# A change to a kernel

A Trainium2 kernel in raw Bass. Each change is traced through the code before it is run; then its result is given, and at the end why.

## The inputs

From the reference program:

~~~python
kernel_name = 'mk_xattn_ffn_d2_seqx_r8_3f48c3'
~~~

The reference program's inputs, by name, type and shape:

~~~text
x: float32 [16, 64, 512]
ctx_4096: float32 [16, 64, 512]
L0_ffn_U1: float32 [512, 128]
L0_ffn_V1: float32 [128, 2752]
L0_ffn_U2: float32 [1376, 128]
L0_ffn_V2: float32 [128, 512]
L0_ffn_b1: float32 [2752]
L0_ffn_b2: float32 [512]
L1_xattn_Wq: float32 [1536, 512]
L1_xattn_Wk: float32 [384, 512]
L1_xattn_Wv: float32 [384, 512]
L1_xattn_Wo: float32 [512, 1536]
L1_ffn_gate_w: float32 [16, 512]
L1_ffn_bias: float32 [16]
L1_ffn_Wg: float32 [16, 256, 512]
L1_ffn_Wu: float32 [16, 256, 512]
L1_ffn_Wd: float32 [16, 512, 256]
L1_ffn_Sg: float32 [256, 512]
L1_ffn_Su: float32 [256, 512]
L1_ffn_Sd: float32 [512, 256]
~~~

## The kernel

This version passes the check below. Parts that the changes do not touch are left out, as marked.

~~~python
from contextlib import ExitStack
import concourse.bass as bass
from concourse import mybir
F32 = mybir.dt.float32
I32 = mybir.dt.int32
U32 = mybir.dt.uint32
ALU = mybir.AluOpType
ACT = mybir.ActivationFunctionType
AX_X = mybir.AxisListType.X
P = 128
QD = 32
B, S, D = 16, 64, 512
T = B * S
J = T // P
KC = D // P
DH = 8
RANK, INTER = 128, 1376
NF = -(-INTER // P)
LASTF = INTER - (NF - 1) * P
G, HG, HD = 4, 4, 96
NQT = G * 3
E, I, TOPK = 16, 256, 4
EW = (KC + I // P) * D
COLS = (48, 48, 48, 48, E, E)
COL0 = (0, 48, 96, 144, 192, 208)
TW = 224
TILES = T * TOPK // P + E - 1
RING = 4
EARLY = 4
EPS = 1e-5
SCALE = float(HD) ** -0.5
def build(nc, x_d, ctx_d, ctxT_d, cst_d, u1_d, v1_d, u2_d, v2_d, b1_d, b2_d,
          wq_d, wk_d, wv_d, wo_d, gw_d, gb_d, we_d, ws_d, free_d, out_d):
    slot_d = nc.dram_tensor("slot_rows", ((P + 1) * P, D), F32, kind="Internal").ap()
    quads_d = slot_d.rearrange("(c a j) (b e) -> c b j a e", a=4, j=QD, b=4)
    prob_d = nc.dram_tensor("probabilities", (2, P, D), F32, kind="Internal").ap()
    pquad_d = prob_d.rearrange("n (a j) (b e) -> n b j a e", a=4, b=4)
    id_d = nc.dram_tensor("slots", (P, 2 * P), F32, kind="Internal").ap()
    with ExitStack() as stack:
        def sb(name, shape, dt=F32):
            return stack.enter_context(nc.sbuf_tensor(name, shape, dt))
        def sem(name):
            return stack.enter_context(nc.semaphore(name))
        xr = sb("xr", [P, J, D])
# ... lines 45 to 47 left out
        r3 = sb("r3", [P, 6144])
        r4 = sb("r4", [P, 3072])
        rq = sb("rq", [P, 8192])
        kv = sb("kv", [P, 14336])
# ... lines 52 to 61 left out
        landed = cst[:, c0 + 153:c0 + 154]
# ... lines 63 to 69 left out
        v1 = r3[:, 512:512 + 2 * INTER]
        u2 = r3[:, 3264:3264 + NF * RANK].rearrange("p (c r) -> p c r", c=NF)
        v2 = r3[:, 4672:5184]
        b2 = r3[:, 5184:5696]
        b1 = r3[:, 5696:5696 + 2 * NF]
        wo = r3[:, 0:6144].rearrange("p (m d) -> p m d", m=NQT)
        ek = r4[:, 0:1024].rearrange("p (n d) -> p n d", n=2)
        eq = r4[:, 1024:2048].rearrange("p (n d) -> p n d", n=2)
        ekT = r4[:, 2048:3072].rearrange("p (n c) -> p n c", n=2)
        oT = r4[:, 0:3072].rearrange("p (n m t) -> p n m t", n=2, m=NQT)
        qT = rq[:, :].rearrange("p (n b h s) -> p n b h s", n=2, b=4, h=G * HG)
        hs = rq[:, 0:1024].rearrange("p (n t) -> p n t", n=2)
        ha = rq[:, 1024:2048].rearrange("p (n t) -> p n t", n=2)
# ... lines 83 to 86 left out
        wk = rq[:, 4096:4096 + KC * G * HD].rearrange("p (k m) -> p k m", k=KC)
        wv = rq[:, 5632:5632 + KC * G * HD].rearrange("p (k m) -> p k m", k=KC)
        kT = kv[:, 0:8192].rearrange("p (g b s) -> p g b s", g=G, b=B)
        v = kv[:, 8192:14336].rearrange("p (b c) -> p b c", b=B)
        ering = kv[:, 0:RING * EW]
# ... lines 92 to 94 left out
        xrow = rq[:, 0:1024].rearrange("p (n d) -> p n d", n=2)
        xT = rq[:, 1024:2048].rearrange("p (n c) -> p n c", n=2)
# ... lines 97 to 138 left out
        head = sb("head", [P, 8], I32)
# ... lines 140 to 145 left out
        ps = stack.enter_context(nc.psum_tensor("ps", [P, 8, 512], F32))
# ... lines 147 to 151 left out
        s_wk = sem("wk_loaded")
        s_wv = sem("wv_loaded")
        s_ct = [sem(f"ctxT_loaded{h}") for h in range(J // 2)]
        s_ffw = sem("ffn_weights_loaded")
        s_small = sem("gate_weights_loaded")
        s_wq = sem("wq_loaded")
        s_wo = sem("wo_loaded")
        s_ws = sem("shared_weights_loaded")
        s_ms = sem("memsets_done")
        s_idz = sem("slots_freed")
        s_pad = sem("free_rows_zeroed")
        chain_v = sem("vector_chain")
        chain_p = sem("pool_chain")
# ... lines 165 to 171 left out
        s_trc = sem("transposes_copied")
# ... lines 173 to 179 left out
        s_pr = sem("kv_projection_done")
        s_prc = sem("kv_projection_copied")
# ... lines 182 to 190 left out
        s_q = sem("q_done")
# ... lines 192 to 224 left out
        s_x4 = sem("x4_done")
        s_wdma = [sem(f"expert_weights_dma{i}") for i in range(2)]
        s_w = sem("expert_weights_ready")
        s_giw = sem("pool_waits_passed")
        s_gx = [sem(f"rows_loaded{i}") for i in range(2)]
        s_txc = sem("rows_transposed")
        s_eg = sem("expert_gate_up_done")
# ... lines 232 to 239 left out
        s_out = sem("output_started")
        ctx_units = []
# ... lines 242 to 244 left out
        lat_units = []
        for h in range(2):
            lat_units.append([("k", t, h, 1) for t in range(3)] + [("v", j, 1) for j in range(4 * h, 4 * h + 4)])
        prog = []
        fill = list(ctx_units)
        def unit():
            return ("kv", fill.pop(0))
# ... lines 252 to 288 left out
                    prog.append(("ln_t", *beside[i - 1]))
            prog += [("f_z", h, NF - 1), ("f_oz", h)]
            if h == 0:
                prog.append(("f_in", 1))
            for j in (range(1), range(4, 8))[h]:
                prog.append(("f_out", j))
        for i, u in enumerate(lat_units[0]):
            if i < 4:
                prog.append(("ln_stat", 2, 4 + i))
            prog.append(("kv", u))
            if i < 4:
                prog.append(("ln_z", 2, 4 + i))
            if 1 <= i < 5:
                prog.append(("ln_t", 2, 3 + i))
        for i, u in enumerate(lat_units[1]):
            prog.append(("kv", u))
            if i in (1, 3, 5, 6):
                prog.append(("q", 0, (1, 3, 5, 6).index(i)))
        NU = 2 * B
        tail_of = ((10, 1, "ln_z"), (11, 2, "ln_t"), (12, 1, "gate"), (13, 1, "place"))
        WAY = [((7, 0, "op0"), (9, 0, "op1"), (9, 1, "ln_stat")) + tail_of,
               ((7, 0, "op0"), (8, 0, "op1"), (9, 1, "ln_stat")) + tail_of,
               ((6, 0, "op0"), (7, 0, "op1"), (7, 1, "ln_stat"), (8, 1, "ln_z"), (9, 2, "ln_t"), (9, 1, "gate"),
                (10, 1, "place"))]
        def way(n, place):
            here = [(what, 3, j) if what[:3] == "ln_" else (what, j)
                    for j in range(J) for off, at, what in WAY[(j >= 4) + (j >= 5)] if at == place and n == 4 * j + off]
            prog.extend(sorted(here, key=lambda step: step[0] != "ln_z"))
        BESIDE = {25: (0,), 28: (1,), 29: (2,)}
        since = len(prog)
        for n in range(NU + 1):
            if n < NU:
                prog.append(("s", n))
            prog += [("gate_v", step[1]) for step in prog[since:] if step[0] == "gate"]
            since = len(prog)
            for j in BESIDE.get(n, ()):
                prog.append(("sh_gu", j))
            if n < NU:
                prog.append(("pn", n))
            q, r = n // 8, n % 8
            if q < 3 and r % 2 == 0:
                prog.append(("q", q + 1, r // 2))
# ... lines 331 to 344 left out
        def order(kinds):
            return {step: i for i, step in enumerate(p for p in prog if p[0] in kinds)}
        TRN = order(("a_t", "ln_t", "gate", "place", "count"))
        KVN = order(("kv",))
        LNN = order(("ln_z",))
        STN = order(("a_stat", "ln_stat"))
        block = stack.enter_context(nc.Block())
        def halves(unit):
            return slice(S * unit[-1], S * unit[-1] + S)
        def load_block(eng, block_of, par, landed):
            for b in range(4):
                eng.dma_start(xrow[b * QD:(b + 1) * QD, par, :].rearrange("p (a e) -> p a e", a=4),
                              quads_d[bass.ds(block_of, 1), b, :, :, :].rearrange("x j a e -> (x j) a e")).then_inc(landed, 16)
        def shared_down(j):
            return ps[:, (6 if j < J - 2 else 4) + j % 2, :]
        @block.sync
        def _(sp):
            sp.dma_start(crow[:, 0, :], ctx_d[0:P, :]).then_inc(s_c[0], 16)
            sp.dma_start(cst[:, 0:2 * P], cst_d[:, 0:2 * P]).then_inc(s_cst, 16)
            for j in range(J):
                if j:
                    sp.dma_start(crow[:, j, :], ctx_d[j * P:(j + 1) * P, :]).then_inc(s_c[j], 16)
                sp.dma_start(xr[:, j, :], x_d[j * P:(j + 1) * P, :]).then_inc(s_x[j], 16)
                if j in (2, 4):
                    h = j // 2 + 1
# ... lines 370 to 391 left out
            sp.wait_ge(s_ncm, J)
            sp.wait_ge(s_pr, len(ctx_units))
            sp.dma_start(wq, wq_d.rearrange("p (k m) -> p k m", k=KC)).then_inc(s_wq, 16)
            sp.wait_ge(s_fo, J)
            sp.wait_ge(s_xb, J)
            sp.wait_ge(s_act, 2 * NF)
            sp.dma_start(wo, wo_d.rearrange("p (m d) -> p m d", m=NQT)).then_inc(s_wo, 16)
            for n in range(NU):
                sp.wait_ge(s_pn, n + 1)
                sp.dma_start(prob_d[n % 2], prob[:, n % 2, :, :, :].rearrange("p b u i -> p (b u i)")).then_inc(s_pst[n % 2], 16)
                if n:
                    sp.wait_ge(s_ptv, n)
                sp.wait_ge(s_pst[n % 2], 16 * (n // 2 + 1))
                for b in range(4):
                    sp.dma_start(pquad[b * QD:(b + 1) * QD, :].rearrange("p (a e) -> p a e", a=4),
                                 pquad_d[n % 2, b, :, :, :]).then_inc(s_pld, 16)
                if n == 22:
                    sp.wait_ge(s_q, 4 * G)
                    sp.dma_start(wsh, ws_d).then_inc(s_ws, 16)
            sp.wait_ge(s_tabl, 1)
            sp.wait_ge(s_o, NU)
            loads = sp.value_load(head[0:1, 2:3], min_val=TOPK, max_val=E)
            first = sp.value_load(head[0:1, 0:1], min_val=0, max_val=E - 1)
            sp.dma_start(ering[:, 0:EW], we_d[bass.ds(first, 1), :, :].rearrange("a p n -> (a p) n")).then_inc(s_wdma[0], 16)
            sp.wait_ge(s_tab, 1)
            for k in range(TOPK):
                sp.wait_ge(s_zs[k], 16 * J)
            for i in range(2):
                block_of = sp.value_load(tab[0:1, i:i + 1], min_val=0, max_val=P)
                load_block(sp, block_of, i, s_gx[i])
            sp.wait_ge(s_wdma[0], 16)
            sp.sem_inc(s_w, 1)
            second = sp.value_load(head[0:1, 1:2], min_val=0, max_val=E - 1)
            sp.dma_start(ering[:, EW:2 * EW], we_d[bass.ds(second, 1), :, :].rearrange("a p n -> (a p) n")).then_inc(s_wdma[1], 16)
            sp.wait_ge(s_wdma[1], 16)
            sp.sem_inc(s_w, 1)
            for j in range(J - 3, J):
                sp.wait_ge(s_x4, j + 1)
                sp.dma_start(out_d[j * P:(j + 1) * P, :], xr[:, j, :]).then_inc(s_out, 16)
            sp.wait_ge(s_tab, 1)
            with sp.Fori(2, loads) as o:
                expert = sp.value_load(tab[0:1, bass.ds(o + COL0[4], 1)], min_val=0, max_val=E - 1)
                free = sp.value_load(tab[0:1, bass.ds(o + COL0[5], 1)], min_val=0, max_val=TILES)
                at = sp.value_load(ringi[0:1, bass.ds(o, 1)], min_val=0, max_val=(RING - 1) * EW)
                sp.wait_ge(s_ed, free + 1)
                sp.dma_start(ering[:, bass.ds(at, EW)],
                             we_d[bass.ds(expert, 1), :, :].rearrange("a p n -> (a p) n")).then_inc(s_wdma[1], 16)
                sp.wait_ge(s_wdma[1], 16 * o)
                sp.sem_inc(s_w, 1)
        @block.gpsimd
        def _(pool):
            def link(ins, n=[0]):
                n[0] += 1
                ins.then_inc(chain_p, 1)
                pool.wait_ge(chain_p, n[0])
# ... lines 447 to 452 left out
            def root(col):
                stats[0] += 1
                pool.wait_ge(s_stat, stats[0])
                link(pool.tensor_scalar(ve[:, col:col + 1], mv[:, col, 1:2], EPS, None, ALU.add))
                pool.tensor_tensor(rstd[:, col:col + 1], ve[:, col:col + 1], half[:, :], ALU.pow).then_inc(s_rstd, 1)
            def place_ids(j):
                for k in range(TOPK):
                    if j:
                        pool.wait_ge(s_sc[k], 16 * j)
                    pool.indirect_dma_start(
                        out=id_d.rearrange("a (b c) -> (a b) c", c=2),
                        out_offset=bass.IndirectOffsetOnAxis(ap=sloti[:, j, k:k + 1], axis=0),
                        in_=tokw[:, j, k, :], in_offset=None).then_inc(s_sc[k], 16)
# ... lines 466 to 521 left out
            def rows_before(i):
                return pool.value_load(tab[0:1, bass.ds(i + COL0[3], 1)], min_val=16, max_val=8 * TILES + 16)
# ... lines 524 to 529 left out
            for i in range(4):
                add_rows(tail + i, i % 2, rows_before(tail + i))
            pool.wait_ge(s_ys[0], 8 * tail + 32)
            pool.wait_ge(s_ys[1], 8 * tail + 32)
        @block.scalar
        def _(act):
            for h in range(2):
                act.dma_start(ctxT[:, :, h * 256:(h + 1) * 256], ctxT_d[:, :, h * 256:(h + 1) * 256]).then_inc(s_ct[h], 16)
                if h == 0:
                    act.dma_start(wv, wv_d.rearrange("p (k m) -> p k m", k=KC)).then_inc(s_wv, 16)
            act.dma_start(wk, wk_d.rearrange("p (k m) -> p k m", k=KC)).then_inc(s_wk, 16)
            act.wait_ge(s_ms, 2)
            act.activation(ssum[:, 0, :], zero[:, 0:4], ACT.Exp)
            def copied(step, dst):
                n = TRN[step]
                act.wait_ge(s_tr, n + 1)
                act.copy(dst, ps[:, n % 2, :] if len(dst.shape) == 2 else
                         ps[:, n % 2, :].rearrange("p (k t) -> p k t", k=KC)).then_inc(s_trc, 1)
            def out_rows(j):
                act.wait_ge(s_x4, j + 1)
                act.dma_start(out_d[j * P:(j + 1) * P, :], xr[:, j, :]).then_inc(s_out, 16)
            for step in prog:
                kind = step[0]
                if kind == "a_prep":
                    j = step[1]
                    act.wait_ge(s_c[j], 16)
                    act.wait_ge(s_ncm, j + 1)
                    if j >= 2:
                        act.wait_ge(s_tr, TRN[("a_t", j - 2)] + 1)
                    act.activation(ek[:, j % 2, :], crow[:, j, :], ACT.Exp, bias=ncm[:, j:j + 1],
                                   accum_out=ksum[:, j:j + 1]).then_inc(s_ek, 1)
# ... lines 561 to 572 left out
                    copied(step, ekT[:, j % 2, :])
                elif kind == "ln_t":
                    copied(step, zT[:, :, step[2] * P:(step[2] + 1) * P])
                elif kind == "kv":
                    unit = step[1]
                    n = KVN[step]
                    bank = ps[:, 6 + n % 2, :]
                    act.wait_ge(s_pr, n + 1)
                    if unit[0] == "k":
                        _, t, h, _ = unit
                        bs = slice(8 * h, 8 * h + 8)
                        act.copy(kT[0:HD, t, bs, halves(unit)],
                                 bank[0:HD, :].rearrange("p (b s) -> p b s", b=8))
                        act.copy(kT[32 * t:32 * t + 32, 3, bs, halves(unit)],
                                 bank[HD:P, :].rearrange("p (b s) -> p b s", b=8)).then_inc(s_prc, 1)
                    else:
                        j = unit[1]
                        act.copy(v[halves(unit), 2 * j, :], bank[0:S, 0:G * HD])
                        act.copy(v[halves(unit), 2 * j + 1, :], bank[S:P, 0:G * HD]).then_inc(s_prc, 1)
                elif kind == "f_in":
                    h = step[1]
# ... lines 594 to 628 left out
                elif kind == "gate":
# ... lines 630 to 632 left out
                    if j:
                        act.wait_ge(s_mk, j)
                    act.activation(gsc[:, 0, :], ps[:, n % 2, 0:E], ACT.Exp, scale=-1.0).then_inc(s_trc, 1)
                elif kind in ("place", "count"):
                    n = TRN[step]
                    act.wait_ge(s_tr, n + 1)
                    if kind == "count":
                        act.copy(nE, ps[:, n % 2, 0:E]).then_inc(s_trc, 1)
                    else:
                        if step[1]:
                            act.wait_ge(s_sl, step[1])
                        act.copy(pos[:, :], ps[:, n % 2, 0:E]).then_inc(s_trc, 1)
                elif kind == "sh_gu":
                    j = step[1]
# ... lines 647 to 659 left out
                    j = step[1]
                    act.wait_ge(s_ht, j + 1)
                    act.copy(zgT[:, j % 2, :], ps[:, 2 + j % 2, 0:I]).then_inc(s_htc, 1)
                elif kind == "tables":
                    act.wait_ge(s_tabt, 1)
                    act.copy(tab[:, :], ps[0:1, 1, 0:TW]).then_inc(s_tab, 1)
                elif kind == "sh_d" and step[1] >= 3:
                    out_rows(step[1] - 3)
            def z_copy(i, par):
                act.wait_ge(s_tz, i + 1)
                act.copy(zgT[:, par, :], ps[:, 2 + par, 0:I]).then_inc(s_tzc, 1)
            def silu(i, par):
                act.wait_ge(s_eg, i + 1)
                act.activation(sg[:, par, :], ps[:, 4 + par, 0:I], ACT.Silu).then_inc(s_esil, 1)
            def x_load(i, par):
                block_of = act.value_load(tab[0:1, bass.ds(i, 1)], min_val=0, max_val=P)
                act.wait_ge(s_txc, i - 1)
                load_block(act, block_of, par, s_gx[par])
            act.wait_ge(s_tabl, 1)
            act.wait_ge(s_tab, 1)
            tail = act.value_load(head[0:1, 4:5], min_val=28, max_val=TILES - 3)
            def act_step(i, par, more=True):
                z_copy(i - 1, 1 - par)
                if more:
                    x_load(i + 3, 1 - par)
                silu(i, par)
# ... lines 686 to 708 left out
        def _(dve):
            count = [0]
            def link(ins):
                count[0] += 1
                ins.then_inc(chain_v, 1)
                dve.wait_ge(chain_v, count[0])
            def probs(n):
                dve.wait_ge(s_p, n + 1)
                link(dve.reciprocal(srs[:, n % 4, :], ssum[:, n % 4, :]))
                dve.tensor_tensor(prob[:, n % 2, :, :, :], prob[:, n % 2, :, :, :],
                                  srs[:, n % 4, :].rearrange("p (b u i) -> p b u i", b=1, i=1).to_broadcast((P, 4, 4, QD)),
                                  ALU.mult).then_inc(s_pn, 1)
            def pick(row, j, to):
                link(dve.tensor_tensor(ohs[:, :, :], onehot[:, j, :, :],
                                       row.rearrange("p (a e) -> p a e", a=1).to_broadcast((P, TOPK, E)), ALU.mult))
                link(dve.tensor_reduce(to, ohs[:, :, :], AX_X, ALU.add))
# ... lines 725 to 728 left out
            def chosen(to, row, op, key, values):
                link(dve.scalar_tensor_tensor(hit, row, key, values, op, ALU.mult))
                return dve.tensor_reduce(to, hit, AX_X, ALU.add)
            def route_loads():
# ... lines 733 to 749 left out
                link(dve.tensor_scalar(tf[:, 4:5], tf[:, 5:6], 2.0, -4.0, ALU.mult, ALU.add))
                dve.tensor_copy(head[:, 0:5], tf[:, 0:5]).then_inc(s_tabl, 1)
            def route_columns():
                behind = tf[:, 6:7]
# ... lines 754 to 763 left out
                link(chosen(cols[:, 2:3], iota16, ALU.is_equal, order, ringo))
                link(chosen(cols[:, 3:4], startT, ALU.is_equal, part, used))
                link(dve.tensor_tensor(cols[:, 3:4], cols[:, 3:4], behind, ALU.max))
                link(dve.tensor_scalar(cols[:, 3:4], cols[:, 3:4], 16.0, landed, ALU.mult, ALU.add))
                link(chosen(cols[:, 4:5], ordx, ALU.is_equal, part, ue))
                chosen(cols[:, 5:6], ordx, ALU.is_equal, part4, eu).then_inc(s_tabc, 1)
            def stat(col, src):
                link(dve.bn_stats(st[:, col % 2, :], src))
                dve.bn_aggr(mv[:, col, :], st[:, col % 2, :]).then_inc(s_stat, 1)
            for step in prog:
                kind = step[0]
                if kind == "a_stat":
                    j = step[1]
# ... lines 777 to 916 left out
                elif kind == "place":
                    j = step[1]
                    dve.wait_ge(s_trc, TRN[step] + 1)
                    dve.wait_ge(s_mk, j + 1)
                    link(dve.tensor_tensor(slot[:, :], pos[:, :], iota16c, ALU.add))
# ... lines 922 to 930 left out
                    j = step[1]
                    dve.wait_ge(s_hsil, j + 1)
                    dve.tensor_tensor(zs[:, j, :], ps[:, 4 + j % 2, I:2 * I], sg[:, j % 2, :],
                                      ALU.mult).then_inc(s_hz, 1)
                elif kind == "sh_d":
                    j = step[1]
                    dve.wait_ge(s_hd, j + 1)
                    dve.wait_ge(s_x3, j + 1)
                    dve.tensor_tensor(xr[:, j, :], shared_down(j), xr[:, j, :], ALU.add).then_inc(s_x4, 1)
            def turn(i, par):
                dve.wait_ge(s_gx[par], i * 32 + (64 if par == 0 else 32))
                if not isinstance(i, int) or i >= 2:
                    dve.wait_ge(s_eg, i - 1)
                dve.transpose(xT[:, par, :].rearrange("p (k a j) -> p a k j", k=KC, a=4),
                              xrow[:, par, :].rearrange("p (a k i) -> p a k i", a=4, k=KC)).then_inc(s_txc, 1)
            def mul(i, par):
                dve.wait_ge(s_esil, i + 1)
                dve.tensor_tensor(zg[:, par, :], ps[:, 4 + par, I:2 * I], sg[:, par, :], ALU.mult).then_inc(s_ez, 1)
            def column(i):
                return dve.value_load(tab[0:1, bass.ds(i, 1)], min_val=0, max_val=P)
            def y_copy(i, par):
                col = column(i)
                dve.wait_ge(s_ed, i + 2)
                if not isinstance(i, int) or i >= 2:
                    dve.wait_ge(s_ys[par], i * 8 if par == 0 else i * 8 - 8)
                dve.tensor_scalar(yrow[:, par, :], ps[:, 6 + par, :], wts[:, bass.ds(col, 1)], None,
                                  ALU.mult).then_inc(s_yc, 1)
            dve.wait_ge(s_tabl, 1)
            tail = dve.value_load(head[0:1, 4:5], min_val=28, max_val=TILES - 3)
            turn(0, 0)
            turn(1, 1)
            for i in range(3):
                mul(i, i % 2)
                if i < 2:
                    turn(i + 2, i % 2)
            dve.wait_ge(s_ids, 1)
            y_copy(0, 0)
            turn(4, 0)
            y_copy(1, 1)
            mul(3, 1)
            with dve.Fori(4, tail + 2, 2) as n:
                for i, par in ((n, 0), (n + 1, 1)):
                    turn(i + 1, 1 - par)
                    y_copy(i - 2, par)
                    mul(i, par)
            turn(tail + 3, 1)
            for i in range(2):
                y_copy(tail + i, i)
                mul(tail + 2 + i, i)
            for i in range(2):
                y_copy(tail + 2 + i, i)
        @block.tensor
        def _(pe):
            pe.wait_ge(s_cst, 16)
            def tbank(step):
                n = TRN[step]
                if n >= 2:
                    pe.wait_ge(s_trc, n - 1)
                return ps[:, n % 2, :]
            def transposes(bank, src, n):
                for c in range(n):
                    mm = pe.transpose(bank[:, c * P:(c + 1) * P], src[:, c * P:(c + 1) * P], ident)
                return mm
            def normed(layer, j):
                pe.wait_ge(s_trc, TRN[("ln_t", layer, j)] + 1)
            def dense(out, lhs, rhs, n):
                for k in range(n):
                    mm = pe.matmul(out, lhs(k), rhs(k), start=(k == 0), stop=(k == n - 1))
                return mm
            for step in prog:
# ... lines 1001 to 1005 left out
                elif kind == "a_kvs":
                    j = step[1]
                    pe.wait_ge(s_trc, TRN[("a_t", j)] + 1)
                    pe.wait_ge(s_ct[j // 2], 16)
                    if j >= 2:
                        pe.wait_ge(s_kvm, j - 1)
                    dense(ps[:, 2 + j % 2, 0:P], lambda k: ekT[:, j % 2, k * P:(k + 1) * P],
                          lambda k: ctxT[:, k, j * P:(j + 1) * P], KC).then_inc(s_kvs, 1)
                elif kind == "a_out":
                    j = step[1]
# ... lines 1016 to 1020 left out
                    pe.matmul(ps[:, 5, :], blk8, eq[:, j % 2, :], start=True, stop=True).then_inc(s_a, 1)
                elif kind == "kv":
                    unit = step[1]
                    n = KVN[step]
                    lat = unit[-1]
                    src = zT if lat else ctxT
                    js = range(4 * unit[2], 4 * unit[2] + 4) if unit[0] == "k" else (unit[1],)
                    if n >= 2:
                        pe.wait_ge(s_prc, n - 1)
                    if n == len(ctx_units):
                        pe.wait_ge(s_x2, J)
                    if lat:
                        for j in js:
                            normed(2, j)
                    else:
                        for j in js[::2]:
                            pe.wait_ge(s_ct[j // 2], 16)
                    if unit[0] == "k":
                        pe.wait_ge(s_wk, 16)
                        t, h = unit[1:3]
                        dense(ps[:, 6 + n % 2, :], lambda k: wk[:, k, t * P:(t + 1) * P],
                              lambda k: src[:, k, h * 512:(h + 1) * 512], KC).then_inc(s_pr, 1)
                    else:
                        pe.wait_ge(s_wv, 16)
                        j = unit[1]
                        dense(ps[:, 6 + n % 2, 0:G * HD], lambda k: src[:, k, j * P:(j + 1) * P],
                              lambda k: wv[:, k, :], KC).then_inc(s_pr, 1)
                elif kind == "ln_t":
                    n = LNN[("ln_z", *step[1:])]
                    pe.wait_ge(s_z, n + 1)
                    transposes(tbank(step), zrow[:, n % 2, :], KC).then_inc(s_tr, 1)
                elif kind == "f_in":
                    h = step[1]
                    for j in range(4 * h, 4 * h + 4):
                        normed(1, j)
                    if h == 0:
                        pe.wait_ge(s_ffw, 6 * 16)
                        pe.wait_ge(s_prc, len(ctx_units))
                    else:
                        pe.wait_ge(s_ptc, 1)
# ... lines 1061 to 1108 left out
                                   lambda k: zT[:, k, 256 * q:256 * q + 256], KC)
                    mm.then_inc(s_q, 1)
                elif kind == "s":
                    n = step[1]
                    b, hf = divmod(n, 2)
                    q = b // 4
                    if n == 0:
                        pe.wait_ge(s_prc, len(ctx_units) + 14)
                    pe.wait_ge(s_qca, 4 * q + 2 * hf + 2)
                    pe.wait_ge(s_qcv, 4 * q + 2 * hf + 2)
                    if n >= 2:
                        pe.wait_ge(s_p, n - 1)
                    for u in range(4):
                        g = 2 * hf + u // 2
# ... lines 1123 to 1137 left out
                    mm.then_inc(s_o, 1)
                elif kind in ("op0", "op1"):
                    j = step[1]
                    pe.wait_ge(s_oc, 4 * j + (3 if kind == "op0" else 4))
                    if kind == "op0":
                        if j == 0:
                            pe.wait_ge(s_wo, 16)
                        else:
                            pe.wait_ge(s_x3, j)
                    for m in range(NQT // 2 * int(kind[2]), NQT // 2 * (int(kind[2]) + 1)):
                        mm = pe.matmul(ps[:, 7, :], oT[:, j % 2, m, :], wo[:, m, :], start=(m == 0), stop=(m == NQT - 1))
                    if kind == "op1":
                        mm.then_inc(s_op, 1)
                elif kind == "gate":
                    j = step[1]
                    normed(3, j)
# ... lines 1154 to 1156 left out
                elif kind == "place":
# ... lines 1158 to 1163 left out
                    pe.matmul(bank[:, 0:E], tri, mask[:, j, :], start=True, stop=False)
                    pe.matmul(bank[:, 0:E], ones, mcum[:, j, :], start=False, stop=True).then_inc(s_tr, 1)
                elif kind == "count":
                    pe.wait_ge(s_mk, J)
                    pe.matmul(tbank(step)[:, 0:E], ones, mcum[:, J, :], start=True, stop=True).then_inc(s_tr, 1)
                elif kind == "sh_gu":
# ... lines 1170 to 1179 left out
                    dense(ps[:, 4 + j % 2, :], lambda k: zT[:, k, j * P:(j + 1) * P],
                          lambda k: wsh[:, k * D:(k + 1) * D], KC).then_inc(s_hg, 1)
                elif kind == "sh_t":
                    j = step[1]
# ... lines 1184 to 1189 left out
                elif kind == "tables":
                    pe.wait_ge(s_tabc, 1)
                    pe.wait_ge(s_trc, len(TRN))
                    for c in range(6):
                        mm = pe.matmul(ps[0:1, 1, COL0[c]:COL0[c] + COLS[c]], cols[:, c:c + 1], ident[:, 0:COLS[c]],
                                       start=True, stop=True)
                    mm.then_inc(s_tabt, 1)
                elif kind == "sh_d" and step[1] < J - 1:
                    j = step[1]
                    pe.wait_ge(s_htc, j + 1)
                    if j == 0:
                        pe.wait_ge(s_oc, NU)
                        pe.wait_ge(s_x3, J)
                    if 2 <= j < J - 2:
                        pe.wait_ge(s_x4, j - 1)
                    dense(shared_down(j), lambda c: zgT[:, j % 2, c * P:(c + 1) * P],
                          lambda c: wsh[:, (KC + c) * D:(KC + c + 1) * D], I // P).then_inc(s_hd, 1)
            def last_down():
                j = J - 1
                pe.wait_ge(s_htc, j + 1)
                dense(shared_down(j), lambda c: zgT[:, j % 2, c * P:(c + 1) * P],
                      lambda c: wsh[:, (KC + c) * D:(KC + c + 1) * D], I // P).then_inc(s_hd, 1)
            def up(sem, value):
                if not isinstance(value, int) or value > 0:
                    pe.wait_ge(sem, value)
            def slot_of(i):
                return pe.value_load(tab[0:1, bass.ds(i + 96, 1)], min_val=0, max_val=(RING - 1) * EW)
            def load_of(i):
                return pe.value_load(tab[0:1, bass.ds(i + 48, 1)], min_val=1, max_val=E)
            def gate_up(i, par, load, at):
                pe.wait_ge(s_w, load)
                pe.wait_ge(s_txc, i + 1)
                up(s_ez, i - 1)
                dense(ps[:, 4 + par, :], lambda k: xT[:, par, k * P:(k + 1) * P],
                      lambda k: ering[:, bass.ds(at + k * D, D)], KC).then_inc(s_eg, 1)
            def act_in(i, par, copied):
                pe.wait_ge(s_ez, i + 1)
                up(s_tzc, copied)
                transposes(ps[:, 2 + par, :], zg[:, par, :], I // P).then_inc(s_tz, 1)
            def down(i, par, copied, at):
                pe.wait_ge(s_tzc, i + 1)
                up(s_yc, copied)
                dense(ps[:, 6 + par, :], lambda c: zgT[:, par, c * P:(c + 1) * P],
                      lambda c: ering[:, bass.ds(at + (KC + c) * D, D)], I // P).then_inc(s_ed, 1)
            pe.wait_ge(s_tabl, 1)
            pe.wait_ge(s_tab, 1)
            first = load_of(0), slot_of(0)
            last_down()
            def pe_step(i, par, copied=None):
                old = slot_of(i - 2)
                load, at = load_of(i), slot_of(i)
                down(i - 2, par, i - 3 if copied is None else copied, old)
                act_in(i - 1, 1 - par, i - 2)
                gate_up(i, par, load, at)
            pe.wait_ge(s_trc, len(TRN))
            pe.wait_ge(s_x4, J)
            pe.sem_inc(s_ed, 1)
            gate_up(0, 0, *first)
            load, at = load_of(1), slot_of(1)
            gate_up(1, 1, load, at)
            act_in(0, 0, 0)
            load, at = load_of(2), slot_of(2)
            old = slot_of(0)
            gate_up(2, 0, load, at)
            act_in(1, 1, 0)
            down(0, 0, 0, old)
            pe.wait_ge(s_idl, 16)
            for c in range(2):
                mm = pe.transpose(ps[:, 0, c * P:(c + 1) * P], idrow[:, :, c], ident)
            mm.then_inc(s_idt, 1)
            pe_step(3, 1)
            tail = pe.value_load(head[0:1, 4:5], min_val=28, max_val=TILES - 3)
# ... lines 1262 to 1274 left out
_INS = ["x", "ctx", "ctxT", "consts", "U1", "V1", "U2", "V2", "b1", "b2", "Wq", "Wk", "Wv", "Wo",
        "gate", "bias", "experts", "shared", "free_slots"]
def kernel(**inputs):
# ... lines 1278 to 1283 left out
    def chunks(w):
        n = w.shape[0] // P
        return np.ascontiguousarray(w.reshape(n, P, -1).transpose(1, 0, 2).reshape(P, -1))
# ... lines 1287 to 1316 left out
    def expert(g, u, d, quads=False):
        gu = np.concatenate([g.T, u.T], axis=1)
        if quads:
            gu = gu.reshape(4, KC, QD, 2 * I).transpose(1, 0, 2, 3)
        gu = gu.reshape(KC, P, 2 * I)
        return np.concatenate([gu.transpose(1, 0, 2).reshape(P, -1), chunks(d.T)], axis=1)
# ... lines 1323 to 1337 left out
    for name in _INS:
        arr = np.ascontiguousarray(host[name])
        arrays[f"in_{name}"] = arr
        args.append(nc.dram_tensor(f"in_{name}", arr.shape, _mybir.dt.from_np(arr.dtype), kind="ExternalInput").ap())
    out = nc.dram_tensor("out", (T + P, D), F32, kind="ExternalOutput").ap()
# ... lines 1343 to 1346 left out
~~~

## The check

Each version is built for the chip and then run in the instruction-level simulator with its race detector on. The run must end, and the outputs must be finite and agree with the reference within bounds. A version can fail by a data race, a semaphore race, a deadlock, NaN or inf, wrong values, a read of memory that it has not written, or a refusal by the build. The simulator fills memory that was never written with NaN and refuses most reads of bytes that still belong to an earlier tile. The race detector takes semaphore waits and drains, with what follows from them, as order. Queue order serves between TensorE's matmuls and transposes, except in the row-tile case below; on another engine it does not order a compute instruction's write after an earlier compute instruction's read, whatever the distance. It also counts as data races, when nothing orders them, two engines on one PSUM bank and 32-partition quadrant, reads included; two matmuls from different row tiles of one tiling mode into one bank and quadrant; and two Pool instructions in which different Q7 cores both read or both write the same 16 partitions, the cores being counted from each operand's start partition. A wait on an engine's compute instruction covers its earlier compute instructions. Most reads of SBUF or PSUM bytes last written under another tensor's name are refused, padding included.

## Change 1, to the kernel above

~~~diff
--- before.py
+++ after.py
@@ -26,6 +26,7 @@
 TW = 224
 TILES = T * TOPK // P + E - 1
 RING = 4
+PIECES = EW // D
 EARLY = 4
 EPS = 1e-5
 SCALE = float(HD) ** -0.5
@@ -73,6 +74,8 @@
         b2 = r3[:, 5184:5696]
         b1 = r3[:, 5696:5696 + 2 * NF]
         wo = r3[:, 0:6144].rearrange("p (m d) -> p m d", m=NQT)
+        wk2 = r3[:, 3072:3072 + KC * G * HD].rearrange("p (k m) -> p k m", k=KC)
+        wv2 = r3[:, 4608:4608 + KC * G * HD].rearrange("p (k m) -> p k m", k=KC)
         ek = r4[:, 0:1024].rearrange("p (n d) -> p n d", n=2)
         eq = r4[:, 1024:2048].rearrange("p (n d) -> p n d", n=2)
         ekT = r4[:, 2048:3072].rearrange("p (n c) -> p n c", n=2)
@@ -155,7 +158,8 @@
         s_ffw = sem("ffn_weights_loaded")
         s_small = sem("gate_weights_loaded")
         s_wq = sem("wq_loaded")
-        s_wo = sem("wo_loaded")
+        s_wo = [sem(f"wo_loaded{i}") for i in range(2)]
+        s_wkv2 = sem("wk_wv_loaded_again")
         s_ws = sem("shared_weights_loaded")
         s_ms = sem("memsets_done")
         s_idz = sem("slots_freed")
@@ -292,6 +296,7 @@
                 prog.append(("f_in", 1))
             for j in (range(1), range(4, 8))[h]:
                 prog.append(("f_out", j))
+        prog.append(("q", 0, 0))
         for i, u in enumerate(lat_units[0]):
             if i < 4:
                 prog.append(("ln_stat", 2, 4 + i))
@@ -300,10 +305,8 @@
                 prog.append(("ln_z", 2, 4 + i))
             if 1 <= i < 5:
                 prog.append(("ln_t", 2, 3 + i))
-        for i, u in enumerate(lat_units[1]):
-            prog.append(("kv", u))
-            if i in (1, 3, 5, 6):
-                prog.append(("q", 0, (1, 3, 5, 6).index(i)))
+            if i in (2, 4, 6):
+                prog.append(("q", 0, i // 2))
         NU = 2 * B
         tail_of = ((10, 1, "ln_z"), (11, 2, "ln_t"), (12, 1, "gate"), (13, 1, "place"))
         WAY = [((7, 0, "op0"), (9, 0, "op1"), (9, 1, "ln_stat")) + tail_of,
@@ -313,7 +316,7 @@
         def way(n, place):
             here = [(what, 3, j) if what[:3] == "ln_" else (what, j)
                     for j in range(J) for off, at, what in WAY[(j >= 4) + (j >= 5)] if at == place and n == 4 * j + off]
-            prog.extend(sorted(here, key=lambda step: step[0] != "ln_z"))
+            prog.extend(sorted(here, key=lambda step: ("ln_z", "ln_stat").index(step[0]) if step[0] in ("ln_z", "ln_stat") else 2))
         BESIDE = {25: (0,), 28: (1,), 29: (2,)}
         since = len(prog)
         for n in range(NU + 1):
@@ -321,6 +324,8 @@
                 prog.append(("s", n))
             prog += [("gate_v", step[1]) for step in prog[since:] if step[0] == "gate"]
             since = len(prog)
+            if n < len(lat_units[1]):
+                prog.append(("kv", lat_units[1][n]))
             for j in BESIDE.get(n, ()):
                 prog.append(("sh_gu", j))
             if n < NU:
@@ -351,14 +356,24 @@
         block = stack.enter_context(nc.Block())
         def halves(unit):
             return slice(S * unit[-1], S * unit[-1] + S)
+        def load_expert(sp, expert, at, landed):
+            for c in range(PIECES):
+                sp.dma_start(ering[:, bass.ds(at + c * D, D)],
+                             we_d[bass.ds(expert, 1), :, c * D:(c + 1) * D].rearrange("a p n -> (a p) n")).then_inc(landed, 16)
         def load_block(eng, block_of, par, landed):
             for b in range(4):
                 eng.dma_start(xrow[b * QD:(b + 1) * QD, par, :].rearrange("p (a e) -> p a e", a=4),
                               quads_d[bass.ds(block_of, 1), b, :, :, :].rearrange("x j a e -> (x j) a e")).then_inc(landed, 16)
+        EARLY_KV = len(ctx_units) + len(lat_units[0])
+        def kv_bank(n):
+            return ps[:, 6 + n % 2 if n < EARLY_KV else 7, :]
         def shared_down(j):
-            return ps[:, (6 if j < J - 2 else 4) + j % 2, :]
+            return ps[:, (6 if j < J - 2 else 0) + j % 2, :]
         @block.sync
         def _(sp):
+            def load_wo(i):
+                sp.dma_start(wo[:, 6 * i:6 * i + 6, :], wo_d.rearrange("p (m d) -> p m d", m=NQT)[:, 6 * i:6 * i + 6, :])\
+                    .then_inc(s_wo[i], 16)
             sp.dma_start(crow[:, 0, :], ctx_d[0:P, :]).then_inc(s_c[0], 16)
             sp.dma_start(cst[:, 0:2 * P], cst_d[:, 0:2 * P]).then_inc(s_cst, 16)
             for j in range(J):
@@ -395,7 +410,9 @@
             sp.wait_ge(s_fo, J)
             sp.wait_ge(s_xb, J)
             sp.wait_ge(s_act, 2 * NF)
-            sp.dma_start(wo, wo_d.rearrange("p (m d) -> p m d", m=NQT)).then_inc(s_wo, 16)
+            sp.dma_start(wk2, wk_d.rearrange("p (k m) -> p k m", k=KC)).then_inc(s_wkv2, 16)
+            sp.dma_start(wv2, wv_d.rearrange("p (k m) -> p k m", k=KC)).then_inc(s_wkv2, 16)
+            load_wo(0)
             for n in range(NU):
                 sp.wait_ge(s_pn, n + 1)
                 sp.dma_start(prob_d[n % 2], prob[:, n % 2, :, :, :].rearrange("p b u i -> p (b u i)")).then_inc(s_pst[n % 2], 16)
@@ -405,27 +422,29 @@
                 for b in range(4):
                     sp.dma_start(pquad[b * QD:(b + 1) * QD, :].rearrange("p (a e) -> p a e", a=4),
                                  pquad_d[n % 2, b, :, :, :]).then_inc(s_pld, 16)
+                if n == 6:
+                    sp.wait_ge(s_pr, len(KVN))
+                    load_wo(1)
                 if n == 22:
                     sp.wait_ge(s_q, 4 * G)
                     sp.dma_start(wsh, ws_d).then_inc(s_ws, 16)
             sp.wait_ge(s_tabl, 1)
             sp.wait_ge(s_o, NU)
+            first = sp.value_load(head[0:1, 0:1], min_val=0, max_val=E - 1)
+            load_expert(sp, first, 0, s_wdma[0])
             loads = sp.value_load(head[0:1, 2:3], min_val=TOPK, max_val=E)
-            first = sp.value_load(head[0:1, 0:1], min_val=0, max_val=E - 1)
-            sp.dma_start(ering[:, 0:EW], we_d[bass.ds(first, 1), :, :].rearrange("a p n -> (a p) n")).then_inc(s_wdma[0], 16)
+            second = sp.value_load(head[0:1, 1:2], min_val=0, max_val=E - 1)
             sp.wait_ge(s_tab, 1)
             for k in range(TOPK):
                 sp.wait_ge(s_zs[k], 16 * J)
             for i in range(2):
                 block_of = sp.value_load(tab[0:1, i:i + 1], min_val=0, max_val=P)
                 load_block(sp, block_of, i, s_gx[i])
-            sp.wait_ge(s_wdma[0], 16)
-            sp.sem_inc(s_w, 1)
-            second = sp.value_load(head[0:1, 1:2], min_val=0, max_val=E - 1)
-            sp.dma_start(ering[:, EW:2 * EW], we_d[bass.ds(second, 1), :, :].rearrange("a p n -> (a p) n")).then_inc(s_wdma[1], 16)
-            sp.wait_ge(s_wdma[1], 16)
-            sp.sem_inc(s_w, 1)
-            for j in range(J - 3, J):
+            load_expert(sp, second, EW, s_wdma[1])
+            for i in range(2):
+                sp.wait_ge(s_wdma[i], 16 * PIECES)
+                sp.sem_inc(s_w, 1)
+            for j in range(J):
                 sp.wait_ge(s_x4, j + 1)
                 sp.dma_start(out_d[j * P:(j + 1) * P, :], xr[:, j, :]).then_inc(s_out, 16)
             sp.wait_ge(s_tab, 1)
@@ -434,9 +453,8 @@
                 free = sp.value_load(tab[0:1, bass.ds(o + COL0[5], 1)], min_val=0, max_val=TILES)
                 at = sp.value_load(ringi[0:1, bass.ds(o, 1)], min_val=0, max_val=(RING - 1) * EW)
                 sp.wait_ge(s_ed, free + 1)
-                sp.dma_start(ering[:, bass.ds(at, EW)],
-                             we_d[bass.ds(expert, 1), :, :].rearrange("a p n -> (a p) n")).then_inc(s_wdma[1], 16)
-                sp.wait_ge(s_wdma[1], 16 * o)
+                load_expert(sp, expert, at, s_wdma[1])
+                sp.wait_ge(s_wdma[1], 16 * PIECES * o)
                 sp.sem_inc(s_w, 1)
         @block.gpsimd
         def _(pool):
@@ -545,9 +563,6 @@
                 act.wait_ge(s_tr, n + 1)
                 act.copy(dst, ps[:, n % 2, :] if len(dst.shape) == 2 else
                          ps[:, n % 2, :].rearrange("p (k t) -> p k t", k=KC)).then_inc(s_trc, 1)
-            def out_rows(j):
-                act.wait_ge(s_x4, j + 1)
-                act.dma_start(out_d[j * P:(j + 1) * P, :], xr[:, j, :]).then_inc(s_out, 16)
             for step in prog:
                 kind = step[0]
                 if kind == "a_prep":
@@ -576,7 +591,7 @@
                 elif kind == "kv":
                     unit = step[1]
                     n = KVN[step]
-                    bank = ps[:, 6 + n % 2, :]
+                    bank = kv_bank(n)
                     act.wait_ge(s_pr, n + 1)
                     if unit[0] == "k":
                         _, t, h, _ = unit
@@ -663,8 +678,6 @@
                 elif kind == "tables":
                     act.wait_ge(s_tabt, 1)
                     act.copy(tab[:, :], ps[0:1, 1, 0:TW]).then_inc(s_tab, 1)
-                elif kind == "sh_d" and step[1] >= 3:
-                    out_rows(step[1] - 3)
             def z_copy(i, par):
                 act.wait_ge(s_tz, i + 1)
                 act.copy(zgT[:, par, :], ps[:, 2 + par, 0:I]).then_inc(s_tzc, 1)
@@ -767,6 +780,12 @@
                 link(dve.tensor_scalar(cols[:, 3:4], cols[:, 3:4], 16.0, landed, ALU.mult, ALU.add))
                 link(chosen(cols[:, 4:5], ordx, ALU.is_equal, part, ue))
                 chosen(cols[:, 5:6], ordx, ALU.is_equal, part4, eu).then_inc(s_tabc, 1)
+            def turn(i, par):
+                dve.wait_ge(s_gx[par], i * 32 + (64 if par == 0 else 32))
+                if not isinstance(i, int) or i >= 2:
+                    dve.wait_ge(s_eg, i - 1)
+                dve.transpose(xT[:, par, :].rearrange("p (k a j) -> p a k j", k=KC, a=4),
+                              xrow[:, par, :].rearrange("p (a k i) -> p a k i", a=4, k=KC)).then_inc(s_txc, 1)
             def stat(col, src):
                 link(dve.bn_stats(st[:, col % 2, :], src))
                 dve.bn_aggr(mv[:, col, :], st[:, col % 2, :]).then_inc(s_stat, 1)
@@ -934,15 +953,11 @@
                                       ALU.mult).then_inc(s_hz, 1)
                 elif kind == "sh_d":
                     j = step[1]
+                    if j >= J - 2:
+                        turn(j - (J - 2), j % 2)
                     dve.wait_ge(s_hd, j + 1)
                     dve.wait_ge(s_x3, j + 1)
                     dve.tensor_tensor(xr[:, j, :], shared_down(j), xr[:, j, :], ALU.add).then_inc(s_x4, 1)
-            def turn(i, par):
-                dve.wait_ge(s_gx[par], i * 32 + (64 if par == 0 else 32))
-                if not isinstance(i, int) or i >= 2:
-                    dve.wait_ge(s_eg, i - 1)
-                dve.transpose(xT[:, par, :].rearrange("p (k a j) -> p a k j", k=KC, a=4),
-                              xrow[:, par, :].rearrange("p (a k i) -> p a k i", a=4, k=KC)).then_inc(s_txc, 1)
             def mul(i, par):
                 dve.wait_ge(s_esil, i + 1)
                 dve.tensor_tensor(zg[:, par, :], ps[:, 4 + par, I:2 * I], sg[:, par, :], ALU.mult).then_inc(s_ez, 1)
@@ -957,8 +972,6 @@
                                   ALU.mult).then_inc(s_yc, 1)
             dve.wait_ge(s_tabl, 1)
             tail = dve.value_load(head[0:1, 4:5], min_val=28, max_val=TILES - 3)
-            turn(0, 0)
-            turn(1, 1)
             for i in range(3):
                 mul(i, i % 2)
                 if i < 2:
@@ -966,17 +979,18 @@
             dve.wait_ge(s_ids, 1)
             y_copy(0, 0)
             turn(4, 0)
+            mul(3, 1)
             y_copy(1, 1)
-            mul(3, 1)
             with dve.Fori(4, tail + 2, 2) as n:
                 for i, par in ((n, 0), (n + 1, 1)):
                     turn(i + 1, 1 - par)
+                    mul(i, par)
                     y_copy(i - 2, par)
-                    mul(i, par)
             turn(tail + 3, 1)
-            for i in range(2):
-                y_copy(tail + i, i)
-                mul(tail + 2 + i, i)
+            mul(tail + 2, 0)
+            y_copy(tail, 0)
+            y_copy(tail + 1, 1)
+            mul(tail + 3, 1)
             for i in range(2):
                 y_copy(tail + 2 + i, i)
         @block.tensor
@@ -1024,9 +1038,12 @@
                     n = KVN[step]
                     lat = unit[-1]
                     src = zT if lat else ctxT
+                    weights = (wk, wv) if n < EARLY_KV else (wk2, wv2)
+                    if n == EARLY_KV:
+                        pe.wait_ge(s_wkv2, 32)
                     js = range(4 * unit[2], 4 * unit[2] + 4) if unit[0] == "k" else (unit[1],)
                     if n >= 2:
-                        pe.wait_ge(s_prc, n - 1)
+                        pe.wait_ge(s_prc, n - 1 if n < EARLY_KV else n)
                     if n == len(ctx_units):
                         pe.wait_ge(s_x2, J)
                     if lat:
@@ -1038,13 +1055,13 @@
                     if unit[0] == "k":
                         pe.wait_ge(s_wk, 16)
                         t, h = unit[1:3]
-                        dense(ps[:, 6 + n % 2, :], lambda k: wk[:, k, t * P:(t + 1) * P],
+                        dense(kv_bank(n), lambda k: weights[0][:, k, t * P:(t + 1) * P],
                               lambda k: src[:, k, h * 512:(h + 1) * 512], KC).then_inc(s_pr, 1)
                     else:
                         pe.wait_ge(s_wv, 16)
                         j = unit[1]
-                        dense(ps[:, 6 + n % 2, 0:G * HD], lambda k: src[:, k, j * P:(j + 1) * P],
-                              lambda k: wv[:, k, :], KC).then_inc(s_pr, 1)
+                        dense(kv_bank(n)[:, 0:G * HD], lambda k: src[:, k, j * P:(j + 1) * P],
+                              lambda k: weights[1][:, k, :], KC).then_inc(s_pr, 1)
                 elif kind == "ln_t":
                     n = LNN[("ln_z", *step[1:])]
                     pe.wait_ge(s_z, n + 1)
@@ -1112,8 +1129,8 @@
                     n = step[1]
                     b, hf = divmod(n, 2)
                     q = b // 4
-                    if n == 0:
-                        pe.wait_ge(s_prc, len(ctx_units) + 14)
+                    if n in (0, B):
+                        pe.wait_ge(s_prc, EARLY_KV if n == 0 else len(KVN))
                     pe.wait_ge(s_qca, 4 * q + 2 * hf + 2)
                     pe.wait_ge(s_qcv, 4 * q + 2 * hf + 2)
                     if n >= 2:
@@ -1141,9 +1158,12 @@
                     pe.wait_ge(s_oc, 4 * j + (3 if kind == "op0" else 4))
                     if kind == "op0":
                         if j == 0:
-                            pe.wait_ge(s_wo, 16)
+                            pe.wait_ge(s_wo[0], 16)
+                            pe.wait_ge(s_prc, len(KVN))
                         else:
                             pe.wait_ge(s_x3, j)
+                    elif j == 0:
+                        pe.wait_ge(s_wo[1], 16)
                     for m in range(NQT // 2 * int(kind[2]), NQT // 2 * (int(kind[2]) + 1)):
                         mm = pe.matmul(ps[:, 7, :], oT[:, j % 2, m, :], wo[:, m, :], start=(m == 0), stop=(m == NQT - 1))
                     if kind == "op1":
@@ -1202,6 +1222,8 @@
                         pe.wait_ge(s_x3, J)
                     if 2 <= j < J - 2:
                         pe.wait_ge(s_x4, j - 1)
+                    if j == J - 2:
+                        pe.wait_ge(s_trc, len(TRN))
                     dense(shared_down(j), lambda c: zgT[:, j % 2, c * P:(c + 1) * P],
                           lambda c: wsh[:, (KC + c) * D:(KC + c + 1) * D], I // P).then_inc(s_hd, 1)
             def last_down():
@@ -1241,8 +1263,6 @@
                 down(i - 2, par, i - 3 if copied is None else copied, old)
                 act_in(i - 1, 1 - par, i - 2)
                 gate_up(i, par, load, at)
-            pe.wait_ge(s_trc, len(TRN))
-            pe.wait_ge(s_x4, J)
             pe.sem_inc(s_ed, 1)
             gate_up(0, 0, *first)
             load, at = load_of(1), slot_of(1)
@@ -1252,6 +1272,7 @@
             old = slot_of(0)
             gate_up(2, 0, load, at)
             act_in(1, 1, 0)
+            pe.wait_ge(s_x4, J)
             down(0, 0, 0, old)
             pe.wait_ge(s_idl, 16)
             for c in range(2):
~~~

### Trace

1. Hunks in order:
   - `PIECES = EW // D` = 3072/512 = 6.
   - `wk2` is r3[3072:4608] and `wv2` is r3[4608:6144].
   - `s_wo` becomes two semaphores; `s_wkv2` is new.
   - ("q",0,0) moves ahead of `lat_units[0]`, the other q(0) steps go inside it, and `lat_units[1]` goes beside s(0..6).
   - The `way` sort puts ln_stat second.
   - `load_expert` adds six DMAs; `kv_bank` uses bank 7 for late units; `shared_down(6/7)` uses banks 0/1.
   - SP: wk2/wv2 loads, split wo, piecewise experts, all eight out stores. ACT's out stores are removed.
   - DVE: turn(0) and turn(1) move into sh_d 6 and 7; mul comes before y_copy.
   - PE: waits for weights, banks and wo; the s_trc wait moves, and the s_x4 wait moves later than `sem_inc(s_ed)`.

2. r3 sharing. wo is 12×512 = 6144 columns. `load_wo(0)` covers 0:3072 and `load_wo(1)` covers 3072:6144, exactly wk2+wv2. All the early loads sit behind `s_fo, J`, `s_xb, J` and `s_act, 2 * NF`, the waits that guarded the whole wo before. Could half 1 overwrite wk2 while it is read? At n == 6 SP waits `s_pr, len(KVN)`, so the last kv matmuls are complete. op1(0) waits `s_wo[1]`; op0(0) uses m = 0..5 and waits `s_wo[0]`.

3. Can that SP wait hang? kv unit n is added after s(n), for n = 0..6, before pn(6). PE does not need SP's n = 6 round trip to reach kv 6. The wk2 loads precede SP's loop, and PE waits for 32 at `n == EARLY_KV`; two DMAs add exactly 32. No cycle.

4. Bank 7. For n ≥ EARLY_KV PE waits `s_prc, n`, meaning every earlier unit is copied, which suits a single bank. op0(0) at loop n = 7 waits `s_prc, len(KVN)` before writing bank 7. Bank 6 is freed by s(0)'s `EARLY_KV` wait, and EARLY_KV = ctx units + 7. The printed banks agree.

5. Late K/V data. `lat_units[1]` writes batches 8..15, in both kT (`8 * h`) and v (2j, 2j+1 for j = 4..7). Their first reader is s(16), b = 8, and the `n in (0, B)` wait asks for len(KVN) at 16. Sources are zT columns 512:1024, last written by ln_t(2,7) at i = 4 of the first group. Layer-3 ln_t starts at n = 11, after kv 6. PE reads are ordered before that copy by s_tr.

6. Old wk/wv at rq[4096:7168] would be overwritten by qT block 1, from q(1,0) at n = 0. Late units use wk2/wv2, so only earlier PE reads remain, and a q copy follows PE's s_q.

7. q(0,0) now precedes `pe.wait_ge(s_x2, J)`, which is in the first latent kv. Does q write a bank from which DVE still reads f_out 4..7? The q and f_out banks are in omitted lines. The s_x2 wait stands before banks 6/7 are reused, and q runs in the loop up to n = 22 while sh_gu takes 4/5 from n = 25; that is compatible with q in 4/5, but is not proof. The qT write over hs/ha follows all PE FFN reads, as PE's s_q covers its earlier instructions. The bank question stays a residual risk.

8. `way`: place(j) at 4j+13 meets ln_stat(j+1) at 4(j+1)+9. Only this order changes. TRN does not contain ln_stat, and LNN keeps its relative order. On DVE the stat comes before place; its `link` wait covers the earlier bn_aggr.

9. Expert loads. First: s_wdma[0] reaches 96, wait 96. Second: s_wdma[1] reaches 96, wait 96. Loop o = 2: 192 against 16·6·2 = 192; o = 15: 1440 against 1440. One group is in flight per semaphore, and the full total is awaited. Columns end at 9216+3072 = 12288, inside ering. The DRAM slice has partition stride EW and a = 1, so the merge is legal. The kv overwrite follows `s_o, NU`.

10. Shared banks 0/1. j = 6 uses bank 0 after `s_trc, len(TRN)`. j = 7 uses bank 1; tables' bank-1 data is copied under s_tab, for which PE waits before `last_down`. idt later writes bank 0 after `s_x4, J`, as does down(0) in bank 6. gate_up(0/1) uses 4/5 earlier than x4; those hold only sh_gu output, and `last_down` waits `s_htc, J`, after the zs products PE transposed.

11. turn(0) before DVE's sh_d 6: it needs s_gx[0] = 64, SP needs s_tab and s_zs, and ACT needs s_tabt, which needs DVE's s_tabc. If the DVE route step stood after sh_d 6, this would hang. The prog tail is omitted. For sh_d 7 the passing version already needs s_tabc first, since `last_down` follows PE's s_tab wait; for sh_d 6 no printed line settles it. The new s_trc wait at j == J-2 would be redundant if tables came first, which leaves some doubt. xT bytes were qT, and s_o orders them.

12. SP order: s_w reaches 2 before the out stores, so gate_up(0/1) can run. If tile 2 needs load 3, SP needs s_x4 = 8; `last_down` is already issued and DVE does sh_d 7 inside prog. No cycle. s_ed ≥ 1 no longer implies x4, but SP's loop has itself waited s_x4 = 8, and y_copy(0) asks for 2. Out stores total 8×16 = 128 as before; add_rows is partly left out.

13. mul before y_copy. down(i-2) needs s_yc ≥ i-3. For i = 4, down(2) needs 1: y_copy(0) is done. For i = 5, down(3) needs 2: y_copy(1) precedes the loop. At a middle trip, y_copy up to i-3 precedes mul(i), one more than needed. Tail: mul(tail+2) needs down(tail) with tail-1 copies, and tail exist. y_copy(tail+1) needs s_ed = tail+3, so down(tail+1), with tail copies and no need of mul(tail+3). act_in(3) needs s_ez 4, given by the earlier mul(3). zg reuse: s_esil follows gate_up(i), issued after act_in(i-2), on PE. This closes.

14. Weighing: no printed line shows a fault. The riskiest printed access is wo's second half over wk2/wv2, closed by `sp.wait_ge(s_pr, len(KVN))`. Two residual doubts rest on unseen lines: the place of tables before sh_d 6 (a hang) and q(0,0)'s bank (a race). The forecast is a pass.

Verdict before the run: it passes the check (chance of passing: 66 in 100).

### Result

The version passed the check. It also gave the right result on a Trainium2 chip.

## Why change 1 passed

A near version failed with a data race:

~~~text
RaceCondition: Single-core race (core 0)
WRITE(rq) without proper synchronization with prior op READ(rq) which is PE instruction #383, but this WRITE is only synchronized with PE instructions through #378.
Prior Instruction I-4880 :  PE Matmult wait:S[wk_loaded]>=16 out=[dt.float32@ps_set+3584:[[4096, 128], [1, 512]]] in=[dt.float32@zT_set+512:[[4096, 128], [1, 512]], dt.float32@rq_set+4224:[[8192, 128], [1, 128]]] start_tensor_calc=True stop_tensor_calc=False tile_size=(128, 128) tile_position=(0, 0) 
Current Instruction I-2815 : DVE TensorCopy wait:S[q_done]>=5 out=[dt.float32@rq_set+4288:[[8192, 32], [1024, 4], [1, 64]]] in=[dt.float32@ps_set+395264:[[4096, 32], [1, 256]]] 
~~~

From that version to this one (the hunks that bear on the fault; 3 others are left out):

~~~diff
--- before.py
+++ after.py
@@ -75,4 +75,6 @@
         b1 = r3[:, 5696:5696 + 2 * NF]
         wo = r3[:, 0:6144].rearrange("p (m d) -> p m d", m=NQT)
+        wk2 = r3[:, 3072:3072 + KC * G * HD].rearrange("p (k m) -> p k m", k=KC)
+        wv2 = r3[:, 4608:4608 + KC * G * HD].rearrange("p (k m) -> p k m", k=KC)
         ek = r4[:, 0:1024].rearrange("p (n d) -> p n d", n=2)
         eq = r4[:, 1024:2048].rearrange("p (n d) -> p n d", n=2)
@@ -405,5 +411,7 @@
             sp.wait_ge(s_xb, J)
             sp.wait_ge(s_act, 2 * NF)
-            sp.dma_start(wo, wo_d.rearrange("p (m d) -> p m d", m=NQT)).then_inc(s_wo, 16)
+            sp.dma_start(wk2, wk_d.rearrange("p (k m) -> p k m", k=KC)).then_inc(s_wkv2, 16)
+            sp.dma_start(wv2, wv_d.rearrange("p (k m) -> p k m", k=KC)).then_inc(s_wkv2, 16)
+            load_wo(0)
             for n in range(NU):
                 sp.wait_ge(s_pn, n + 1)
@@ -415,4 +423,7 @@
                     sp.dma_start(pquad[b * QD:(b + 1) * QD, :].rearrange("p (a e) -> p a e", a=4),
                                  pquad_d[n % 2, b, :, :, :]).then_inc(s_pld, 16)
+                if n == 6:
+                    sp.wait_ge(s_pr, len(KVN))
+                    load_wo(1)
                 if n == 22:
                     sp.wait_ge(s_q, 4 * G)
@@ -1028,4 +1039,7 @@
                     lat = unit[-1]
                     src = zT if lat else ctxT
+                    weights = (wk, wv) if n < EARLY_KV else (wk2, wv2)
+                    if n == EARLY_KV:
+                        pe.wait_ge(s_wkv2, 32)
                     js = range(4 * unit[2], 4 * unit[2] + 4) if unit[0] == "k" else (unit[1],)
                     if n >= 2:
@@ -1042,5 +1056,5 @@
                         pe.wait_ge(s_wk, 16)
                         t, h = unit[1:3]
-                        dense(kv_bank(n), lambda k: wk[:, k, t * P:(t + 1) * P],
+                        dense(kv_bank(n), lambda k: weights[0][:, k, t * P:(t + 1) * P],
                               lambda k: src[:, k, h * 512:(h + 1) * 512], KC).then_inc(s_pr, 1)
                     else:
@@ -1048,5 +1062,5 @@
                         j = unit[1]
                         dense(kv_bank(n)[:, 0:G * HD], lambda k: src[:, k, j * P:(j + 1) * P],
-                              lambda k: wv[:, k, :], KC).then_inc(s_pr, 1)
+                              lambda k: weights[1][:, k, :], KC).then_inc(s_pr, 1)
                 elif kind == "ln_t":
                     n = LNN[("ln_z", *step[1:])]
~~~

The three K and four V units of `lat_units[1]` now run beside s(0) to s(6), while ("q",1,0) follows at n = 0. Its copies fill qT block 1, which starts at rq column 4096, where `wk` (4096:5632) and `wv` (5632:7168) lie.

`weights = (wk, wv) if n < EARLY_KV else (wk2, wv2)` keeps this right. The late units read r3 instead, loaded after `sp.wait_ge(s_act, 2 * NF)` and awaited by `pe.wait_ge(s_wkv2, 32)`.

The near version read `wk[:, k, t * P:(t + 1) * P]` in every K unit. Its message names the pair. The matmul reads rq+4224 = 4096 + 128, so t = 1, k = 0, with zT+512 (h = 1), and writes ps+3584, bank 7. The DVE copy writes rq+4288 after `q_done>=5`. The fifth increment is q(1,0), issued at n = 0, but the t = 1 unit comes at n = 1. The wait covers PE only through #378, and the read is #383.

The rule, from the check's text and the message: a wait orders only instructions up to the one that increments. Reusing r3 needs its own guard: `sp.wait_ge(s_pr, len(KVN))` before `load_wo(1)`.

The trace in hindsight. The forecast was right. Step 6 decided it: it placed the old weights at rq[4096:7168], saw q(1,0) at n = 0 overwrite them, and closed that with wk2/wv2. Steps 2 and 3 closed the new r3 reuse: 6 × 512 = 3072 per half of wo, and two DMAs giving 32.

Recounted, step 9 (16·6·15 = 1440), step 4 (seven first-half units) and step 13 (i-2 copies before mul(i), i-3 needed) hold. 

Steps 7 and 11 rested on left-out lines, as they said, and step 13's tail leans on a PE ending partly left out. The pass settles for the checker that q(0,0)'s bank does not race and that the tables come early enough for turn(0). The chip run gave the right result.

To carry over. When matmuls are moved later in a TensorE program, compare each operand's columns with every buffer that shares them, and check whether the semaphore count awaited by the overwriting engine is incremented before or after the moved reads. If weights are reloaded into another shared region, check both the wait before that load and the wait before the region's next reuse.
